# A change to a kernel

A Trainium2 kernel in raw Bass. Each change is traced through the code before it is run; then its result is given, and at the end why.

## The inputs

From the reference program:

~~~python
kernel_name = 'mk_adj_preln_d2_adj_r2_16781a'
_drawn_inputs = setup_inputs
def setup_inputs(seed: int=0):
    np.random.seed(seed)
    _w = jnp.asarray
    def _rec_inputs():
        import jax
        import jax.numpy as jnp
        _gk = jax.random.key(seed)
        x = -0.0002928 + 1 * jax.random.normal(jax.random.fold_in(_gk, 1), (4096, 256), jnp.float32)
        _a = jax.random.bernoulli(jax.random.fold_in(_gk, 2), 0.000976562, (4096, 4096))
        _af = _a.astype(jnp.float32)
        adj = _af
        return (x, adj)
    x, adj = _rec_inputs()
    def _L0_gnn_setup():
        import jax, jax.numpy as jnp
        import numpy as np
        N = 4096
        D_IN = 256
        D_OUT = 256
        NEG_BIG = -9000000000000000.0
        key = jax.random.key(seed)
        kx, ka, kw, kb, kn, ke = jax.random.split(key, 6)
        x = jax.random.normal(kx, (N, D_IN), dtype=jnp.float32)
        adj = (jax.random.uniform(ka, (N, N)) > 0.9).astype(jnp.float32)
        stdv = 1.0 / np.sqrt(D_OUT)
        weight = jax.random.uniform(kw, (D_IN, D_OUT), minval=-stdv, maxval=stdv, dtype=jnp.float32)
        bias = jax.random.uniform(kb, (D_OUT,), minval=-stdv, maxval=stdv, dtype=jnp.float32)
        node_w = jax.random.uniform(kn, (D_IN, 1), minval=-1.0, maxval=1.0, dtype=jnp.float32)
        stdv_e = 1.0 / np.sqrt(D_IN)
        edge_w = jax.random.uniform(ke, (D_IN, D_IN), minval=-stdv_e, maxval=stdv_e, dtype=jnp.float32)
        return {'x': x, 'adj': adj, 'weight': weight, 'bias': bias, 'node_w': node_w, 'edge_w': edge_w}
    _L0_gnn_all = _L0_gnn_setup()
    _L0_gnn_in = {k: v for k, v in _L0_gnn_all.items() if k in ('weight', 'bias', 'node_w', 'edge_w')}
    del _L0_gnn_all
    def _L1_gnn_setup():
        import jax, jax.numpy as jnp
        import numpy as np
        N = 4096
        DIN = 256
        DOUT = 256
        key = jax.random.key(seed)
        k1, k2, k3 = jax.random.split(key, 3)
        H_in = jax.random.normal(k1, (N, DIN), dtype=jnp.float32)
        u = jax.random.uniform(k2, (N, N), dtype=jnp.float32)
        upper = (u < 0.005).astype(jnp.float32)
        upper = jnp.triu(upper, k=1)
        A = upper + upper.T
        limit = np.sqrt(6.0 / (DIN + DOUT)).astype(np.float32)
        W = jax.random.uniform(k3, (DIN, DOUT), dtype=jnp.float32, minval=-limit, maxval=limit)
        return {'H_in': H_in, 'A': A, 'W': W}
    _L1_gnn_all = _L1_gnn_setup()
    _L1_gnn_in = {k: v for k, v in _L1_gnn_all.items() if k in ('W',)}
    del _L1_gnn_all
    return {'x': x, 'adj': adj, 'L0_gnn_weight': _L0_gnn_in['weight'], 'L0_gnn_bias': _L0_gnn_in['bias'], 'L0_gnn_node_w': _L0_gnn_in['node_w'], 'L0_gnn_edge_w': _L0_gnn_in['edge_w'], 'L1_gnn_W': _L1_gnn_in['W']}
def setup_inputs(seed=0):
    import zlib
    import numpy as np
    out = dict(_drawn_inputs(seed))
    spreads = {}
    factors = {'L0_gnn_weight': 8.0, 'L0_gnn_node_w': 8.0, 'L0_gnn_edge_w': 8.0}
    for name, (base, spread) in spreads.items():
        noise = np.random.default_rng([zlib.crc32(name.encode()), seed]).standard_normal(out[name].shape)
        drawn = base * np.exp(spread * noise) if base else spread * noise
        out[name] = jnp.asarray(drawn.astype(out[name].dtype))
    for name, factor in factors.items():
        out[name] = (out[name] * factor).astype(out[name].dtype)
    return out
~~~

## The kernel

This version passes the check below. Parts that the changes do not touch are left out, as marked.

~~~python
from contextlib import ExitStack
import concourse.bass as bass
from concourse import mybir
F32 = mybir.dt.float32
BF16 = mybir.dt.bfloat16
I32 = mybir.dt.int32
U32 = mybir.dt.uint32
ALU = mybir.AluOpType
ACT = mybir.ActivationFunctionType
AX = mybir.AxisListType
P = 128
N = 4096
D = 256
T = N // P
# ... lines 15 to 43 left out
BATCH = 2
NB = T // BATCH
LB = 8
CH = KD + 1
SLOTS = 6
RING = 6
LEAD = 3
ABUF = 3
ADIAG = 3
OFTEN = 3
GRP = 8
GROUPS = [(0, 8), (8, 15), (15, 22), (22, 30), (30, 32)]
# ... lines 56 to 63 stand in the diff
    def by(self, ins):
        return ins.then_inc(self.sem, 1)
    def wait(self, eng, t, k=None):
        eng.wait_ge(self.sem, t * self.per + (self.per if k is None else k))
def edge_path(nc, block, signals, flagged, flag, x, adj, w0, bias, node_w, edge_w, w1, out, table0, table1):
    adj_t = adj.rearrange("(t p) n -> t p n", p=P)
    x_t = x.rearrange("(t p) d -> p t d", p=P)
    t0_t = table0[0:N, :].rearrange("(t p) d -> p t d", p=P)
    t1_t = table1[0:N, :].rearrange("(t p) d -> p t d", p=P)
    out_t = out.rearrange("(t p) d -> t p d", p=P)
    ctx = ExitStack()
    with ctx:
# ... lines 76 to 83 left out
        X = sb("X", [P, T, D])
# ... lines 85 to 100 left out
        VE = sb("VE", [P, GRP, 2])
        RT2 = sb("RT2", [P, GRP, 2])
        VE0 = sb("VE0", [P, T // GRP, GRP])
        SQ0 = sb("SQ0", [P, T // GRP, GRP])
# ... lines 105 to 113 left out
        BIAS = sb("BIAS", [P, D])
# ... lines 115 to 118 left out
        ident = sb("ident", [P, P])
        below = sb("below", [P, P])
        epos = sb("epos", [P, W2 * P])
        ones = sb("ones", [P, P])
# ... lines 123 to 156 left out
        st = sb("st", [P, 2, 6])
        junk = sb("junk", [P, N // 2], BF16)
        JF = junk[:].bitcast(F32)
        EW = JF[:, 0:KC * D].rearrange("p (c n) -> p c n", c=KC)
        EWT = JF[:, KC * D:].rearrange("p (c n) -> p c n", c=KC)
        zs = sb("zs", [P, 8])
        badm, badn = DIST[:, 0, 0:T], DIST[:, 1, 0:T]
        bC = [bank("code0"), bank("code1")]
        bL, bG, bB, bW, bZ, bO = (bank(n) for n in ("lists", "g_rows", "by_row", "at_edges", "z", "o"))
        PL = bL[:, 0:LO + 1 + L]
# ... lines 167 to 173 stand in the diff
        OT = JF.rearrange("p (b d) -> p b d", b=4)[:, 2:4, :]
        AF = A[:].rearrange("p b n -> p (b n)")
        fresh = [0]
        def af(n):
            fresh[0] += n
            assert fresh[0] <= ABUF * N
            return AF[:, fresh[0] - n:fresh[0]]
        MK = af(T * L2).rearrange("p (t k) -> p t k", t=T)
        CUM2 = af(T * L2).rearrange("p (t k) -> p t k", t=T)
        VAL2 = af(T * L2).rearrange("p (t k) -> p t k", t=T)
# ... lines 184 to 202 left out
        in_x = [sem(f"x_in{i}") for i in range(T // GRP)]
# ... lines 204 to 210 left out
        h0, xb, turned0, ht0, g_ps, g_sb, logit = (sig(n) for n in ("h0", "x_plus_bias", "h0_turned", "h0T_kept", "g_product", "g_kept", "node_logit"))
        stored0 = [sem(f"table0_stored{i}") for i in range(T // GRP)]
        node = sem("node_softmax_steps")
        code, top8, cleared, found, checked = sig("coded"), sig("top8"), sig("top8_cleared"), sig("found"), sig("squares_summed", 2)
        dec = Signal(sem("decoded"), 12 + BATCH)
        count, nbrd, half = sig("counted"), sig("nbr_direct"), sig("half")
        prefix, place = sig("prefix"), Signal(sem("placed"), 3)
        dist, rmat, listed = sig("distance"), sig("rows_matrix"), sig("listed")
        match, jr, nbr, row, rtm = (sig(n) for n in ("match", "nbr_summed", "nbr", "edge_row", "edge_matrix"))
# ... lines 220 to 224 left out
        zt_ps, zt_sb, o_ps, x1, stat1, aggr1 = (sig(n) for n in ("z_product", "z_kept", "o_product", "x1", "stats1", "means1"))
# ... lines 226 to 231 left out
        halves2 = sig("halves_added", 2)
        row2, negc2 = sig("rows_listed2"), sig("centres2")
        gd = [sem(f"direct_gathered{i}") for i in range(DRING)]
        gc = [sem(f"chunk_gathered{i}") for i in range(CRING)]
        stored1 = [sem("table1_stored_first"), sem("table1_stored_last")]
        gsoon = sem("soon_gathered")
        end_d, end_p = sem("flag_dve"), sem("flag_turned")
        ysum, yd, turned1, y_ps, y_sb, o1_ps, o1_sb, o_add = (sig(n) for n in ("direct_summed", "y_summed", "y_turned", "y_product", "y_kept", "o1_product", "o1_kept", "o1_added"))
        stored = [sem(f"out_stored{i}") for i in range(2)]
# ... lines 241 to 251 stand in the diff
            for i in range(NGRP):
                g = slice(i * GRP, (i + 1) * GRP)
                sp.dma_start(X[:, g, :], x_t[:, g, :]).then_inc(in_x[i], 16)
                if i == 0:
                    sp.dma_start(NW[:], node_w.rearrange("n o -> o n").broadcast_to([P, D])).then_inc(in_n, 16)
                    sp.dma_start(BIAS[:], bias.rearrange("(o n) -> o n", o=1).broadcast_to([P, D])).then_inc(in_n, 16)
            def load(t):
                if t >= ABUF:
                    code.wait(sp, t - ABUF)
# ... lines 261 to 267 left out
            for i in range(NGRP):
                h0.wait(sp, (i + 1) * GRP - 1)
                sp.dma_start(t0_t[:, i * GRP:(i + 1) * GRP, :], G[:, i * GRP:(i + 1) * GRP, 0:D]).then_inc(stored0[i], 16)
# ... lines 271 to 280 left out
        def _(g):
# ... lines 282 to 291 left out
            for i in range(NGRP):
# ... lines 293 to 326 left out
        def _(v):
# ... lines 328 to 330 left out
            V.memset(ones[:], 1.0).then_inc(c_dve, 1)
# ... lines 332 to 336 left out
            V.tensor_scalar(ident[:], col1[:], par1[:], None, ALU.is_equal).then_inc(c_dve, 1)
            V.tensor_scalar(below[:], col1[:], par1[:], None, ALU.is_gt).then_inc(c_dve, 1)
            V.tensor_scalar(LST[:, :, L2], tile1[:], par1[:], None, ALU.add).then_inc(c_dve, 1)
            v.wait_ge(edge_prod, 1)
            V.tensor_copy(JF[:, KC * D:], bZ[:]).then_inc(edge_prod, 1)
            def v_stat(t):
                if t % GRP == 0:
                    v.wait_ge(in_x[t // GRP], 16)
                stat0.by(V.bn_stats(st[:, t % 2, :], X[:, t, :]))
                stat0.wait(v, t)
                aggr0.by(V.bn_aggr(MV[:, t, :], st[:, t % 2, :]))
            def roots0(i):
                gs = slice(i * GRP, (i + 1) * GRP)
# ... lines 350 to 353 left out
            def keep_ht(t):
                turned0.wait(v, t)
                if t >= 2:
                    g_ps.wait(v, t - 2)
                ht0.by(V.tensor_copy(HT[:, t % 2].rearrange("p c n -> p (c n)"), turned_in(t)))
# ... lines 359 to 369 left out
            def decode(b):
                ts = slice(b * BATCH, (b + 1) * BATCH)
                ls = slice(b * BATCH % LB, b * BATCH % LB + BATCH)
# ... lines 373 to 375 left out
                found.wait(v, ts.stop - 1)
# ... lines 377 to 389 left out
                dec.by(V.tensor_scalar(VAL[:, ts, :], WB[:, :, 0:L], float(BLK), None, ALU.is_ge))
# ... lines 391 to 393 left out
                if ts.stop > LB:
                    smask.wait(v, ts.stop - 1 - LB)
                dec.by(V.tensor_scalar(PEN[:, ls, :], VAL[:, ts, :], NEG_BIG, -NEG_BIG, ALU.mult, ALU.add))
                step(8 + BATCH)
                dec.by(V.scalar_tensor_tensor(LST[:, ts, L2 + 1:L2 + 1 + L], EI[:], -1.0, WN[:], ALU.mult, ALU.add))
                dec.by(V.reduce_sum(DEG[:, ts], VAL[:, ts, :], AX.X))
                for j in range(BATCH):
                    t = b * BATCH + j
                    ins = V.tensor_tensor_scan(CUM[:, t % LB, :], VAL[:, t, KD:L], VAL[:, t, KD:L], 0.0, ALU.add, ALU.bypass)
                ins.then_inc(count.sem, 1)
                step(10 + BATCH)
                dec.by(V.tensor_tensor(DV[:], LST[:, ts, L2 + 1:L2 + 1 + KD], VAL[:, ts, 0:KD], ALU.mult))
                count.wait(v, b)
                half.by(V.tensor_scalar(HALF[:, ts], CUM[:, ls, LO - 1], 0.5, -0.5, ALU.mult, ALU.add))
                step(12 + BATCH)
                nbrd.by(V.tensor_scalar(NBR[:, ts, 0:KD], DV[:], float(BASE), float(N), ALU.add, ALU.min))
            def positions(b):
                ts = slice(b * BATCH, (b + 1) * BATCH)
                ls = slice(b * BATCH % LB, b * BATCH % LB + BATCH)
                prefix.wait(v, b)
                place.by(V.tensor_tensor(PLC[:], CUM[:, ls, :], PFX.unsqueeze(2).broadcast_to([P, BATCH, LO]), ALU.add))
                half.wait(v, b)
                place.by(V.scalar_tensor_tensor(NEGC[:, ts], PFX, -1.0, HALF[:, ts], ALU.mult, ALU.subtract))
                place.wait(v, b, 1)
                place.by(V.tensor_tensor(LST[:, ts, L2 - LO:L2], PLC[:], VAL[:, ts, KD:L], ALU.mult))
            def rows_matrix(t):
                dist.wait(v, t)
                if t >= RING:
                    wt_ps.wait(v, t - RING)
                rmat.by(V.tensor_scalar(R[:, t % RING, :], DIST[:, t % 2, :], HALF[:, t:t + 1], None, ALU.is_le))
            def matches(t):
                listed.wait(v, t)
                match.by(V.tensor_scalar(MAT[:, t % RING, :], PL[:, 0:LO], par1[:], None, ALU.is_equal))
                row.by(V.tensor_scalar(ROW[:, t:t + 1], PL[:, LO:LO + 1], -float(t * P), None, ALU.add))
            def neighbours(t):
                match.wait(v, t)
                jr.by(V.tensor_tensor_reduce(out=tl[:], in0=PL[:, LO + 1 + KD:], in1=MAT[:, t % RING, :], scale=1.0, scalar=0.0,
                                             op0=ALU.mult, op1=ALU.add, accum_out=js[:]))
            def last_neighbour(t):
                jr.wait(v, t)
                nbr.by(V.tensor_scalar(NBR[:, t, KD:CH], js[:], float(BASE), float(N), ALU.add, ALU.min))
            def edge_matrix(t, signal):
                row.wait(v, t)
                signal.by(V.tensor_scalar(RT[:, t % RING, :], col1[:], ROW[:, t:t + 1], None, ALU.is_equal))
            def direct_score(t, k):
# ... lines 439 to 446 left out
                score.by(V.tensor_tensor_reduce(out=prod[:, n % 2], in0=G[:, t, 0:D], in1=HJ[:, t % SLOTS, k, :], scale=1.0, scalar=0.0,
                                                op0=ALU.mult, op1=ALU.add, accum_out=SD[:, t % RING, k:k + 1]))
            def edge_score(t):
# ... lines 450 to 452 left out
                score.by(V.tensor_tensor_reduce(out=prod[:, n % 2], in0=bG[:, 0:D], in1=HJ[:, t % SLOTS, KD, :], scale=1.0, scalar=0.0,
                                                op0=ALU.mult, op1=ALU.add, accum_out=SO[:, t % 2:t % 2 + 1]))
# ... lines 455 to 463 left out
            def row_max(t):
                smask.wait(v, t)
                smax.by(V.tensor_reduce(MS[:, t % 2:t % 2 + 1], SR[:, t % 2, :], AX.X, ALU.min))
            def diagonal(t, k):
# ... lines 468 to 471 left out
                diag.by(V.tensor_scalar(DG[:, t % 2, k, :], ident[:], EX[:, t % 2, k:k + 1], None, ALU.mult))
            def edge_weight(t):
                wt_ps.wait(v, t)
                wedge.by(V.tensor_tensor_reduce(out=tl[:], in0=WT, in1=MAT[:, t % RING, :], scale=1.0, scalar=0.0,
                                                op0=ALU.mult, op1=ALU.add, accum_out=WE[:, t % 2:t % 2 + 1]))
            def weighted_matrix(t):
                wedge.wait(v, t)
                diag.by(V.tensor_scalar(DG[:, t % 2, KD, :], RT[:, t % RING, :], WE[:, t % 2:t % 2 + 1], None, ALU.mult))
            def inverse(t):
                expd.wait(v, t)
# ... lines 482 to 493 stand in the diff
                stat1.by(V.bn_stats(st[:, t % 2, :], X[:, t, :]))
            def means1(t):
                stat1.wait(v, t)
                aggr1.by(V.bn_aggr(MV[:, t, :], st[:, t % 2, :]))
            def norm_a(i):
                a, b = GROUPS[i]
                aggr1.wait(v, b - 1)
                V.tensor_scalar_add(VE[:, 0:b - a, 0], MV[:, a:b, 1], EPS)
                ve1.by(V.tensor_scalar_add(VE[:, 0:b - a, 1], DEG[:, a:b], 1.0))
# ... lines 503 to 511 left out
            def variance0(i):
                aggr0.wait(v, (i + 1) * GRP - 1)
                ve0.by(V.tensor_scalar_add(VE0[:, i, :], MV[:, i * GRP:(i + 1) * GRP, 1], EPS))
            for i in range(NGRP):
                for t in range(i * GRP, (i + 1) * GRP):
                    v_stat(t)
                    if i >= 1 and t % GRP == 1:
                        roots0(i - 1)
                variance0(i)
                if i == 0:
                    v.wait_ge(edge_prod, 3)
                    V.tensor_copy(MZ[:].rearrange("p c n -> p (c n)"), bO[:]).then_inc(edge_prod, 1)
                    for k in range(NBLK):
                        ins = V.tensor_scalar(POW[:, k, :], ident[:], float(BLK << k), None, ALU.mult)
                    ins.then_inc(c_pow, 1)
            roots0(NGRP - 1)
            def node_logit(t):
                h0.wait(v, t)
                if t == 0:
                    v.wait_ge(in_n, 32)
                    v.wait_ge(zero_in, 32)
                    v.wait_ge(c_hj, 1)
                if t >= 2:
# ... lines 535 to 540 stand in the diff
                rest(n)
            decode(0)
            positions(0)
            top(2)
# ... lines 545 to 575 stand in the diff
                checked.wait(v, T - 1)
                p_dve.by(V.memset(MK, 1.0))
                p_dve.by(V.memset(SX[:, 0:1], 0.0))
                p_dve.by(V.memset(JS2, 0.0))
                p_dve.by(V.tensor_copy(L16[:, :, L2], par1[:].broadcast_to([P, T])))
                step(1)
                p_dve.by(V.memset(MK[:, :, 0], 0.0))
                p_dve.by(V.tensor_copy(VAL2[:, :, 0:L2 - 1], VAL[:, :, K2:]))
                p_dve.by(V.memset(VAL2[:, SOON:, L2 - 1], 0.0))
                p_dve.by(V.memset(E0[:, SOON:], 1.0))
# ... lines 586 to 589 left out
                p_dve.by(V.tensor_tensor_scan(CUM2.rearrange("p t k -> p (t k)"), MK.rearrange("p t k -> p (t k)"),
                                              VAL2.rearrange("p t k -> p (t k)"), 0.0, ALU.mult, ALU.add))
                step(12)
                p_dve.by(V.tensor_scalar(HALF2, CUM2[:, :, L2 - 1], 0.5, -0.5, ALU.mult, ALU.add))
            def stream_b():
                step = lambda k: p_dve.wait(v, 0, k)
                v.wait_ge(p_ps, 1)
                p_dve.by(V.tensor_tensor_scan(SX[:, 1:], TOT2, mark2[:], 0.0, ALU.add, ALU.max))
                step(14)
                p_dve.by(V.tensor_tensor(RS2, PFX2, SX[:, 0:T], ALU.add))
# ... lines 600 to 603 left out
                p_dve.by(V.tensor_tensor(PLC2, CUM2, BASE2.unsqueeze(2).broadcast_to([P, T, L2]), ALU.add))
                negc2.by(V.scalar_tensor_tensor(NEGC2, BASE2, -1.0, HALF2, ALU.mult, ALU.subtract))
                p_dve.by(V.tensor_scalar(L16[:, :, L2 + 1:], LST[:, :, L2 + 1 + K2:], float(BASE - MIDDLE), None, ALU.add))
# ... lines 607 to 614 left out
            def lists2(t):
# ... lines 616 to 618 left out
                lst2.by(V.tensor_tensor(MAT2[:, 0:n, :], pl[:, :, 0:L2], eabs[:, 0:n].unsqueeze(2).broadcast_to([P, n, L2]), ALU.is_equal))
# ... lines 620 to 625 left out
                lst2.by(V.reduce_sum(js2[:, 0:n], TL2[:, 0:n, :], AX.X))
                lst2.wait(v, t, 3)
                lst2.by(V.tensor_tensor(JS2[:, l:l + n], JS2[:, l:l + n], js2[:, 0:n], ALU.add))
                lst2.wait(v, t, 4)
                acc2.by(V.tensor_scalar(NBR2[:, l:l + n], JS2[:, l:l + n], float(MIDDLE), None, ALU.add))
            def edges2(t):
# ... lines 632 to 635 left out
                rt2.by(V.tensor_tensor(RT2S[:, t % 2, 0:n * P].rearrange("p (c n) -> p c n", c=n), col1[:].unsqueeze(1).broadcast_to([P, n, P]),
                                       ROW2[:, t % RROWS, 0:n].unsqueeze(2).broadcast_to([P, n, P]), ALU.is_equal))
            def flag_rows():
                checked.wait(v, T - 1)
                V.tensor_reduce(badn, SQ[:], AX.X, ALU.add).then_inc(end_d, 1)
# ... lines 641 to 645 left out
                V.scalar_tensor_tensor(badm, badn, float(P - 1), badm, ALU.is_gt, ALU.max).then_inc(end_d, 1)
                v.wait_ge(end_d, 4)
                V.tensor_tensor(badn, SX[:, 1:], mark2[:], ALU.subtract).then_inc(end_d, 1)
                v.wait_ge(end_d, 5)
                V.scalar_tensor_tensor(badn, badn, float(SLACK2), badm, ALU.is_gt, ALU.max).then_inc(end_d, 1)
                v.wait_ge(end_d, 6)
                V.reduce_max(zs[:, 6:7], badn, AX.X).then_inc(end_d, 1)
            def flag_all():
                v.wait_ge(end_p, 1)
                V.reduce_max(zs[0:1, 7:8], FROW, AX.X).then_inc(end_d, 1)
# ... lines 656 to 662 stand in the diff
                    matches(i)
                if c:
# ... lines 665 to 686 stand in the diff
                    edge_matrix(i, rtm)
                if w:
                    direct_score(i - 2, 3)
                if f:
                    top(i + LEAD)
                if w:
                    direct_score(i - 2, 4)
                if f:
# ... lines 695 to 709 stand in the diff
                if z:
                    attended(i - 5)
                if c:
                    inverse(i - 3)
                    edge_weight(i - 3)
                if z:
# ... lines 716 to 734 stand in the diff
                    if b == i - (5 if b < T else 4):
# ... lines 736 to 744 stand in the diff
                    stream_b()
                if i == T + 2:
                    flag_rows()
                if i == T + 4:
                    flag_all()
            edges2(0)
            rows2(AHEAD)
            h1.wait(v, T - 1)
            for t in range(T + 3):
                if t < T:
# ... lines 755 to 757 left out
                    halves2.by(V.scalar_tensor_tensor(YD[:, t % 2, :], EA[:, t % SOON, :], E0[:, t:t + 1], G[:, t, 0:D], ALU.mult, ALU.add))
                    halves2.by(V.tensor_tensor(YA[:, t % 2, :], HJF[:, t % DRING * (K2 - 1), :], HJF[:, t % DRING * (K2 - 1) + 1, :], ALU.add))
                if 0 <= t - 3 < T:
# ... lines 761 to 764 left out
                    o_add.by(V.tensor_tensor(OT[:, n % 2, :], Y2[:, n % 2, :], X[:, n, :], ALU.add))
                if t < T:
                    halves2.wait(v, t)
                    ysum.by(V.tensor_tensor(YD[:, t % 2, :], YA[:, t % 2, :], YD[:, t % 2, :], ALU.add))
# ... lines 769 to 774 left out
                if t < T:
# ... lines 776 to 779 left out
                    yd.by(V.tensor_tensor(YS[:, t % 2, :], bY[t % 2][:, 0:D], YD[:, t % 2, :], ALU.add))
        @block.scalar
        def _(a):
# ... lines 783 to 789 left out
            def g_keep(t):
                g_ps.wait(a, t)
                a.wait_ge(stored0[t // GRP], 16)
                logit.wait(a, t)
                g_sb.by(S_.copy(G[:, t, :], PP))
            def distance(t):
                place.wait(a, t // BATCH, 2)
                if t >= 2:
                    rmat.wait(a, t - 2)
                dist.by(S_.activation(DIST[:, t % 2, :], epos[:, 0:P], ACT.Abs, bias=NEGC[:, t:t + 1]))
# ... lines 800 to 814 left out
            def diagonal(t, k):
# ... lines 816 to 819 left out
                diag_a.by(S_.activation(DG[:, t % 2, k, :], ident[:], ACT.Relu, scale=EX[:, t % 2, k:k + 1]))
# ... lines 821 to 825 left out
            def next_h(t):
# ... lines 827 to 829 left out
                h1.by(S_.activation(G[:, t, 0:D], X[:, t, :], ACT.Relu, bias=NEGM[:, t:t + 1], scale=RSTD[:, t:t + 1]))
# ... lines 831 to 835 left out
            S_.copy(HJ[:].rearrange("p s c d -> p (s c) d"), prod[:, 0:1, :].broadcast_to([P, SLOTS * CH, D])).then_inc(c_hj, 1)
            for i in range(NGRP):
                ve0.wait(a, i)
                sq0.by(S_.activation(SQ0[:, i, :], VE0[:, i, :], ACT.Sqrt))
                negm0.wait(a, i)
                for t in range(i * GRP, (i + 1) * GRP):
                    h0.by(S_.activation(G[:, t, 0:D], X[:, t, :], ACT.Relu, bias=NEGM[:, t:t + 1], scale=RSTD[:, t:t + 1]))
            squared = 0
            def squares_next(k):
                nonlocal squared
                for _ in range(min(k, 2 * T - squared)):
                    squares(squared // 2, squared % 2)
# ... lines 848 to 874 stand in the diff
                    if made < ready:
                        next_h(made)
                        made += 1
                for n, (b, e) in enumerate(GROUPS):
                    if e == i - 4:
                        while made < ready:
                            next_h(made)
                            made += 1
                        ve1.wait(a, n)
# ... lines 884 to 906 left out
        def _(pe):
            MM = nc.tensor.matmul
            pe.wait_ge(c_dve, 7)
            pe.wait_ge(in_e, 16)
            for k in range(KC):
                for d in range(KC):
                    mm = nc.tensor.transpose(bZ[:, d * D + k * P:d * D + (k + 1) * P], EW[:, k, d * P:(d + 1) * P], ident[:])
            mm.then_inc(edge_prod, 1)
            pe.wait_ge(edge_prod, 2)
            for k in range(KC):
                for d in range(KC):
                    mm = MM(bO[:, k * D:(k + 1) * D], EWT[:, d, k * P:(k + 1) * P], EWT[:, d, :], start=d == 0, stop=d == KC - 1)
            mm.then_inc(edge_prod, 1)
            pe.wait_ge(edge_prod, 4)
            pe.wait_ge(in_n, 32)
            pe.wait_ge(c_pow, 1)
            def turn0(t):
# ... lines 924 to 930 stand in the diff
                turned0.by(mm)
            def product0(t):
                ht0.wait(pe, t)
                if t >= 1:
                    g_sb.wait(pe, t - 1)
                for c in range(KC):
                    mm = MM(PP, HT[:, t % 2, c, :], MZ[:, c, :], start=c == 0, stop=c == KC - 1)
                g_ps.by(mm)
            def codes(t):
# ... lines 940 to 942 left out
                MM(bC[t % 2][:, 0:BLK], ones_row[:], iota_row[:], start=True, stop=False)
                for k in range(NBLK):
                    mm = MM(bC[t % 2][:, 0:BLK], POW[:, k, :], AH[:, t % ABUF, (NBLK - 1 - k) * BLK:(NBLK - k) * BLK], start=False, stop=k == NBLK - 1)
                code.by(mm)
            def prefixes(b):
                count.wait(pe, b)
                if b >= 1:
                    row.wait(pe, b * BATCH - 1)
                    jr.wait(pe, b * BATCH - 1)
                prefix.by(MM(PFX, below[:], CUM[:, b * BATCH % LB:b * BATCH % LB + BATCH, LO - 1], start=True, stop=True))
            def to_edges2(t):
# ... lines 954 to 959 left out
                for k in range(HIGH2[t] - LOW2[t] + 1):
                    mm = MM(PL2[t % 2][:, k, :], R2[:, t % 2, k * P:(k + 1) * P], L16[:, t, :], start=True, stop=True)
                listed2.by(mm)
            def to_edges(t):
                rmat.wait(pe, t)
                place.wait(pe, t // BATCH)
                if t >= 1:
                    row.wait(pe, t - 1)
                    jr.wait(pe, t - 1)
                listed.by(MM(PL, R[:, t % RING, :], LST[:, t, L2 - LO:L2 + 1 + L], start=True, stop=True))
            def g_edges(t):
                g_sb.wait(pe, t)
                if t >= 1:
                    score.wait(pe, t - 1)
                gexp.by(MM(bG[:, 0:D], R[:, t % RING, :], G[:, t, 0:D], start=True, stop=True))
            def by_row(t):
                scm.wait(pe, t)
                rtm.wait(pe, t)
                if t >= 1:
                    smask.wait(pe, t - 1)
                    wedge.wait(pe, t - 1)
                srow.by(MM(BR, RT[:, t % RING, :], SM[:, t % 2, :], start=True, stop=True))
            def to_weights(t):
                expd.wait(pe, t)
                if t >= 1:
                    wedge.wait(pe, t - 1)
                wt_ps.by(MM(WT, R[:, t % RING, :], EX[:, t % 2, KD:L], start=True, stop=True))
            def weighted(t):
                diag.wait(pe, t)
                diag_a.wait(pe, t)
                if t >= 1:
                    zt_sb.wait(pe, t - 1)
                for d in range(KC):
                    for c in range(CH):
                        mm = MM(bZ[:, d * P:(d + 1) * P], HJ[:, t % SLOTS, c, d * P:(d + 1) * P], DG[:, t % 2, c, :], start=c == 0, stop=c == CH - 1)
# ... lines 995 to 1021 stand in the diff
                if i == T:
                    p_dve.wait(pe, 0, 12)
                    MM(TOT2, ones[:], CUM2[:, :, L2 - 1], start=True, stop=True)
                    MM(PFX2, below[:], CUM2[:, :, L2 - 1], start=True, stop=True).then_inc(p_ps, 1)
                if 0 <= i - 2 < T:
# ... lines 1027 to 1040 stand in the diff
                if 0 <= i - 4 < T:
                    weighted(i - 4)
                if 0 <= i - 3 < T and i >= T:
                    to_weights(i - 3)
                if 0 <= i - 2 < T:
                    by_row(i - 2)
                if 0 <= i - T - 1 < AHEAD:
                    to_edges2(i - T - 1)
                if i == T + 3:
                    pe.wait_ge(end_d, 7)
                    MM(FROW, zs[:, 6:7], ident[:], start=True, stop=True).then_inc(end_p, 1)
            def gathered_sum(t):
# ... lines 1053 to 1055 left out
                for c in range(LOW2[t], HIGH2[t] + 1):
                    pe.wait_ge(gc[c % CRING], 16 * (c // CRING + 1))
                    k = c - LOW2[t]
                    mm = MM(bY[t % 2][:, 0:D], RT2S[:, t % 2, k * P:(k + 1) * P], HJF[:, DRING * (K2 - 1) + c % CRING, :], start=c == LOW2[t], stop=c == HIGH2[t])
                y_ps.by(mm)
            def turn1(t):
# ... lines 1062 to 1064 left out
                for c in range(KC):
                    mm = nc.tensor.transpose(bT[t % 2][:, c * P:(c + 1) * P], YS[:, t % 2, c * P:(c + 1) * P], ident[:])
                turned1.by(mm)
            def convolved(t):
# ... lines 1069 to 1071 left out
                for d in range(KC):
                    mm = MM(bP[t % 2][:, 0:D], ZT[:, t % 2, d, :], W1[:, d, :], start=d == 0, stop=d == KC - 1)
# ... lines 1074 to 1094 left out
def general_path(nc, block, flagged, flag, x, adj, w0, bias, node_w, edge_w, w1, out, table):
# ... lines 1096 to 1098 left out
    with ExitStack() as ctx:
# ... lines 1100 to 1105 left out
        X = sb("X", [P, T, D])
# ... lines 1107 to 1109 left out
        S = sb("S", [P, N])
# ... lines 1111 to 1115 left out
        BIAS = sb("BIAS", [P, D])
        ident = sb("ident", [P, P])
# ... lines 1118 to 1144 left out
        def layernorm(v, ch, t, src, act_sem, act_at):
            ch.link(v, t, nc.vector.tensor_scalar_mul(xc[:], src, 1.0))
            ch.link(v, t, nc.vector.reduce_sum(c1(0), xc[:], AX.X))
            ch.link(v, t, nc.vector.tensor_scalar_mul(c1(1), c1(0), -1.0 / D))
            ch.link(v, t, nc.vector.tensor_scalar_add(xc[:], xc[:], c1(1)))
            ch.link(v, t, nc.vector.tensor_tensor_reduce(out=tmp[:, 0:D], in0=xc[:], in1=xc[:], scale=1.0, scalar=0.0,
                                                         op0=ALU.mult, op1=ALU.add, accum_out=c1(2)))
            ch.link(v, t, nc.vector.tensor_scalar(c1(3), c1(2), 1.0 / D, EPS, ALU.mult, ALU.add))
# ... lines 1153 to 1156 left out
        def _(sp):
            sp.wait_ge(flagged, 1)
            wanted = sp.value_load(flag[0:1, 0:1])
            with sp.If(wanted > 0):
# ... lines 1161 to 1167 left out
                sp.dma_start(X[:], x.rearrange("(t p) d -> p t d", p=P)).then_inc(g_in, 16)
                for dst, src in ((W0, w0), (EW, edge_w), (W1, w1)):
                    sp.dma_start(dst[:], src.rearrange("(c p) n -> p c n", p=P)).then_inc(g_in, 16)
                with nc.allow_non_contiguous_dma(reason="256 values of the node weights"):
                    sp.dma_start(NW[:], node_w.rearrange("(c p) o -> p (c o)", p=P)).then_inc(g_in, 16)
                sp.dma_start(BIAS[:], bias.rearrange("(o n) -> o n", o=1).broadcast_to([P, D])).then_inc(g_in, 16)
# ... lines 1174 to 1189 left out
        def _(g):
            g.wait_ge(flagged, 1)
            wanted = g.value_load(flag[0:1, 0:1])
            with g.If(wanted > 0):
                g.sem_inc(g_begin, 1)
                g.wait_ge(g_begin, 5)
                g.memset(ident[:], 0.0).then_inc(g_id, 1)
                g.wait_ge(g_id, 1)
                g.affine_select(out=ident[:], in_=ident[:], compare_op=ALU.not_equal, fill=1.0, base=0,
# ... lines 1199 to 1202 left out
                g.partition_all_reduce(c1(10), c1(9), P, bass.bass_isa.ReduceOp.add).then_inc(g_pool, 1)
            g.nop()
        @block.vector
        def _(v):
            v.wait_ge(flagged, 1)
            wanted = v.value_load(flag[0:1, 0:1])
            with v.If(wanted > 0):
# ... lines 1210 to 1213 left out
                with v.Fori(0, T) as t:
                    ch.n = 0
                    layernorm(v, ch, t, X[:, t, :], asem[0], t * A1 + 1)
# ... lines 1217 to 1221 left out
                ch.link(v, 0, nc.vector.reduce_max(c1(6), Z[:], AX.X))
# ... lines 1223 to 1229 left out
                with v.Fori(0, T) as t:
# ... lines 1231 to 1233 left out
                    ch.link(v, t, nc.vector.reduce_sum(c1(12), AT[:], AX.X))
                    for c in range(NS):
                        cs = slice(c * SC, (c + 1) * SC)
# ... lines 1237 to 1239 left out
                        ch.link(v, t, nc.vector.scalar_tensor_tensor(S[:, cs], tmp[:], NEG_BIG, S[:, cs], ALU.add, ALU.add))
                    ch.link(v, t, nc.vector.reduce_max(c1(6), S[:], AX.X))
# ... lines 1242 to 1247 left out
                    ch.link(v, t, nc.vector.scalar_tensor_tensor(tmp[:, 0:D], psO[:, 0:D], c1(11), BIAS[:], ALU.mult, ALU.add))
                    ch.link(v, t, nc.vector.tensor_tensor(X[:, t, :], X[:, t, :], tmp[:, 0:D], ALU.add))
                    v.wait_ge(g_tab, t * 16 + 16)
                    layernorm(v, ch, t, X[:, t, :], asem[2], t * A2 + 10)
# ... lines 1252 to 1260 left out
                with v.Fori(0, T) as t:
                    ch.n = 0
                    v.wait_ge(psem[3], t * P3 + P3 + 16)
                    ch.link(v, t, nc.vector.tensor_tensor(xc[:], psO[:, 0:D], SUP[:, t, :], ALU.add))
# ... lines 1265 to 1267 left out
                    ch.link(v, t, nc.vector.scalar_tensor_tensor(hn[:], psQ[:, 0:D], 0.0, X[:, t, :], ALU.max, ALU.add))
# ... lines 1269 to 1304 left out
        def _(pe):
            pe.wait_ge(flagged, 1)
            wanted = pe.value_load(flag[0:1, 0:1])
            with pe.If(wanted > 0):
# ... lines 1309 to 1312 left out
                def turn(src):
                    for c in range(KC):
                        mm = nc.tensor.transpose(psT[0][:, c * P:(c + 1) * P], src[:, c * P:(c + 1) * P], ident[:])
# ... lines 1316 to 1329 left out
                def transposes(src, g):
                    for k in range(SC // P):
                        b = g * (SC // P) + k
                        mm = nc.tensor.transpose(psT[g % 2][:, k * P:(k + 1) * P], src[:, b * P:(b + 1) * P], ident[:])
# ... lines 1334 to 1404 left out
~~~

## The check

Each version is built for the chip and then run in the instruction-level simulator with its race detector on. The run must end, and the outputs must be finite and agree with the reference within bounds. A version can fail by a data race, a semaphore race, a deadlock, NaN or inf, wrong values, a read of memory that it has not written, or a refusal by the build. The simulator fills memory that was never written with NaN and refuses most reads of bytes that still belong to an earlier tile.

## Change 1, to the kernel above

~~~diff
--- before.py
+++ after.py
@@ -56,8 +56,8 @@
 SOON = 20
 FREE = GROUPS[2][1] * P
 BASE = (135 + NBLK - 1) * BLK
-FIRST, THREE = 3, 4
-ZTURN = 4
+PRE, FIRST, THREE = 6, 3, 4
+EARLY = PRE + FIRST * THREE
 class Signal:
     def __init__(self, sem, per=1):
         self.sem, self.per = sem, per
@@ -167,7 +167,7 @@
         WT, BR = bW[:, 0:LO], bW[:, 64:64 + LO]
         PFX = bL[:, 256:256 + BATCH]
         FROW = bL[0:1, 384:384 + P]
-        ZROW, ZALL, ZSUM = bO[0:1, 0:P], bO[:, 264:265], bO[:, 272:273]
+        ZROW, ZALL, ZSUM = FROW, bL[:, 264:265], bL[:, 272:273]
         TP, PP = [b[:, 0:D] for b in (bZ, bO, bB)], bB[:, D:2 * D]
         bT, bP, bY = (bZ, bW), (bO, bB), (bG, bL)
         YD, YS, Y2 = prod, C2, JF.rearrange("p (b d) -> p b d", b=4)[:, 0:2, :]
@@ -241,11 +241,11 @@
         NGRP = T // GRP
         def late(i):
             if i < THREE:
-                return range(FIRST * i, FIRST * i + FIRST)
-            t = i - THREE + FIRST * THREE
-            return range(t, min(t + 1, T))
+                return range(PRE + FIRST * i, PRE + FIRST * (i + 1))
+            t = EARLY + (i - THREE) // 2
+            return range(t, min(t + 1, T)) if i % 2 == 0 else range(0)
         def turned_in(t):
-            return TP[t % 2] if t < FIRST * THREE else TP[2]
+            return TP[t % 2] if t < EARLY else TP[2]
         @block.sync
         def _(sp):
             sp.dma_start(EW, edge_w.rearrange("(c p) n -> p c n", p=P)).then_inc(in_e, 16)
@@ -482,12 +482,14 @@
                 inv.by(V.reciprocal(rs[:, t % 4:t % 4 + 1], es[:, t % 4:t % 4 + 1]))
             def row_scale(t):
                 inv.wait(v, t)
+                if t == 0:
+                    v.wait_ge(node, 9)
                 rscale.by(V.tensor_tensor(rsn[:, t % 2:t % 2 + 1], rs[:, t % 4:t % 4 + 1], NATT[:, t:t + 1], ALU.mult))
             def attended(t):
                 o_ps.wait(v, t)
                 rscale.wait(v, t)
-                if t % GRP == 0:
-                    xb.wait(v, t // GRP)
+                if t % 4 == 0:
+                    xb.wait(v, t // 4)
                 x1.by(V.scalar_tensor_tensor(X[:, t, :], bO[:, 0:D], rsn[:, t % 2:t % 2 + 1], X[:, t, :], ALU.mult, ALU.add))
             def stats1(t):
                 x1.wait(v, t)
@@ -535,6 +537,11 @@
                     logit.wait(v, t - 2)
                 logit.by(V.tensor_tensor_reduce(out=prod[:, t % 2], in0=G[:, t, :], in1=NW[:], scale=1.0, scalar=0.0,
                                                 op0=ALU.mult, op1=ALU.add, accum_out=NL[:, t:t + 1]))
+            def lists(t):
+                matches(t)
+                neighbours(t)
+                last_neighbour(t)
+                edge_matrix(t, rtm)
             for n in range(BATCH):
                 top(n)
                 clear(n)
@@ -545,31 +552,38 @@
             rows_matrix(0)
             clear(2)
             rest(2)
-            for t in range(6):
+            rows_matrix(1)
+            for t in range(PRE):
+                node_logit(t)
+            lists(0)
+            for k in range(PRE):
+                keep_ht(k)
+                for t in range(PRE + 4 * k, min(PRE + 4 * k + 4, T)):
+                    node_logit(t)
+                if k == 0:
+                    lists(1)
+            for t in range(PRE + 4 * PRE, T):
                 node_logit(t)
             def add_bias(i):
+                ts = slice(4 * i, 4 * i + 4)
                 v.wait_ge(in_n, 32)
-                h0.wait(v, (i + 1) * GRP - 1)
-                xb.by(V.tensor_tensor(X[:, i * GRP:(i + 1) * GRP, :], X[:, i * GRP:(i + 1) * GRP, :],
-                                      BIAS[:].unsqueeze(1).broadcast_to([P, GRP, D]), ALU.add))
-            def node_max(i, k):
-                if i == ZTURN and k == 0:
+                h0.wait(v, 4 * i + 3)
+                xb.by(V.tensor_tensor(X[:, ts, :], X[:, ts, :], BIAS[:].unsqueeze(1).broadcast_to([P, 4, D]), ALU.add))
+            def node_step(i):
+                if i == 0:
                     logit.wait(v, T - 1)
                     V.reduce_max(zs[:, 0:1], NL[:], AX.X).then_inc(node, 1)
-                if i == ZTURN and k == 1:
+                if i == 1:
                     v.wait_ge(node, 2)
                     V.reduce_max(zs[0:1, 1:2], ZROW, AX.X).then_inc(node, 1)
-                if i == ZTURN and k == 2:
+                if i == 2:
                     v.wait_ge(node, 4)
                     V.tensor_scalar_mul(zs[:, 2:3], ZALL, -1.0).then_inc(node, 1)
-            def node_scale(i, k):
-                if i == ZTURN + 1 and k == 0:
+                if i == 4:
                     v.wait_ge(node, 7)
                     V.reciprocal(zs[:, 5:6], ZSUM).then_inc(node, 1)
-                if i == ZTURN + 1 and k == 1:
                     v.wait_ge(node, 8)
                     V.tensor_scalar_mul(NATT[:], NATT[:], zs[:, 5:6]).then_inc(node, 1)
-                    v.wait_ge(node, 9)
             def stream():
                 step = lambda k: p_dve.wait(v, 0, k)
                 code.wait(v, T - 1)
@@ -656,7 +670,10 @@
                 v.wait_ge(end_d, 8)
                 V.tensor_copy(flag[0:1, :], zs[0:1, 7:8]).then_inc(flagged, 1)
             for i in range(T + 6):
-                f, u, w, c, z = i + LEAD < T, i < T, 0 <= i - 2 < T, 0 <= i - 3 < T, 0 <= i - 5 < T
+                f, u, w, c, z = i + LEAD < T, 2 <= i < T, 0 <= i - 2 < T, 0 <= i - 3 < T, 0 <= i - 5 < T
+                if i == 1:
+                    positions(1)
+                    rows_matrix(2)
                 if c:
                     mask(i - 3)
                 if u:
@@ -665,22 +682,18 @@
                     row_max(i - 3)
                 if u:
                     neighbours(i)
-                node_max(i, 0)
-                node_scale(i, 0)
                 if 0 <= i - T - 2 < AHEAD:
                     lists2(i - T - 2)
                 if w:
                     direct_score(i - 2, 0)
                 if u:
                     last_neighbour(i)
-                node_scale(i, 1)
                 if z:
                     row_scale(i - 5)
-                for t in late(i)[0:2]:
+                for t in late(i)[0:2 if i else 3]:
                     keep_ht(t)
                 if w:
                     direct_score(i - 2, 1)
-                node_max(i, 1)
                 if w:
                     direct_score(i - 2, 2)
                 if u:
@@ -695,15 +708,14 @@
                     clear(i + LEAD)
                 if w:
                     edge_score(i - 2)
-                if i % BATCH == BATCH - 1 and i + 1 < T:
+                if i > 1 and i % BATCH == BATCH - 1 and i + 1 < T:
                     positions((i + 1) // BATCH)
                 if w:
                     place_score(i - 2)
-                node_max(i, 2)
                 for k in range(ADIAG, KD):
                     if c:
                         diagonal(i - 3, k)
-                for t in late(i)[2:3]:
+                for t in late(i)[2:3] if i else ():
                     keep_ht(t)
                 if f:
                     rest(i + LEAD)
@@ -716,19 +728,16 @@
                     stats1(i - 5)
                 if c:
                     weighted_matrix(i - 3)
-                for t in late(i)[3:4]:
-                    keep_ht(t)
-                if i + 1 < T:
+                if 1 < i < T - 1:
                     rows_matrix(i + 1)
                 if z:
                     means1(i - 5)
-                for t in late(i)[4:]:
-                    keep_ht(t)
                 for n, (_, b) in enumerate(GROUPS):
                     if b == i - 4:
                         norm_a(n)
-                if i % 4 == 0 and 0 <= i // 4 - 1 < NGRP:
-                    add_bias(i // 4 - 1)
+                node_step(i)
+                if i < T // 4:
+                    add_bias(i)
                 if 0 <= i - T - 1 < AHEAD:
                     rows2(i - T - 1)
                 for n, (_, b) in enumerate(GROUPS):
@@ -736,9 +745,6 @@
                         norm_b(n)
                 if f and (i + LEAD) % BATCH == BATCH - 1:
                     decode((i + LEAD) // BATCH)
-                if i < 2:
-                    for t in range(6 + 13 * i, 19 + 13 * i):
-                        node_logit(t)
                 if i == T - 1:
                     stream()
                 if i == T:
@@ -848,27 +854,38 @@
                     squared += 1
             squares_next(2)
             distance(0)
+            distance(1)
             squares_next(1)
+            for t in range(PRE):
+                g_keep(t)
+                if t % 2 == 0:
+                    squares_next(1)
             def node_exp(i):
-                if i == ZTURN:
+                if i == 3:
                     a.wait_ge(node, 5)
                     S_.activation(NATT[:], NL[:], ACT.Exp, bias=zs[:, 2:3], accum_out=zs[:, 3:4]).then_inc(node, 1)
             made = 0
             ready = 0
             for i in range(T + 6):
-                squares_next(1)
+                if 1 <= i < 3:
+                    distance(i + 1)
                 if 0 <= i - 3 < T:
                     exponent(i - 3)
                     for k in range(ADIAG):
                         diagonal(i - 3, k)
-                if i < THREE:
+                if i == 0:
+                    for t in late(i):
+                        g_keep(t)
+                squares_next(1)
+                if 1 <= i < THREE:
                     g_keep(late(i)[0])
+                squares_next(1)
+                if 3 <= i < T - 1:
+                    distance(i + 1)
+                if i > 0:
+                    for t in late(i)[1 if i < THREE else 0:]:
+                        g_keep(t)
                 node_exp(i)
-                squares_next(2 if 4 <= i < 7 else 1)
-                if i + 1 < T:
-                    distance(i + 1)
-                for t in late(i)[1 if i < THREE else 0:]:
-                    g_keep(t)
                 if 0 <= i - 4 < T:
                     keep_z(i - 4)
                 for _ in range(3 if i + LEAD >= T else 1):
@@ -924,7 +941,7 @@
                 h0.wait(pe, t)
                 if t >= 2:
                     ht0.wait(pe, t - 2)
-                if t >= FIRST * THREE:
+                if t >= EARLY:
                     g_sb.wait(pe, t - 1)
                 for c in range(KC):
                     mm = nc.tensor.transpose(turned_in(t)[:, c * P:(c + 1) * P], G[:, t, c * P:(c + 1) * P], ident[:])
@@ -995,27 +1012,34 @@
                 zt_ps.by(mm)
             def attended(t):
                 zt_sb.wait(pe, t)
-                if t == 0:
-                    pe.wait_ge(node, 8)
-                else:
+                if t >= 1:
                     x1.wait(pe, t - 1)
                 for d in range(KC):
                     mm = MM(bO[:, 0:D], ZT[:, t % 2, d, :], W0[:, d, :], start=d == 0, stop=d == KC - 1)
                 o_ps.by(mm)
             for n in range(LEAD):
                 codes(n)
+            turn0(0)
+            turn0(1)
             prefixes(0)
+            to_edges(0)
+            to_edges(1)
+            for t in range(PRE):
+                product0(t)
+                if t + 2 < PRE:
+                    turn0(t + 2)
             for i in range(T + 6):
-                if i < T:
+                if i == 0:
+                    for t in late(i):
+                        turn0(t)
+                        product0(t)
+                if i == 1:
+                    prefixes(1)
+                if 2 <= i < T:
                     to_edges(i)
-                if i == ZTURN:
-                    pe.wait_ge(node, 1)
-                    MM(ZROW, zs[:, 0:1], ident[:], start=True, stop=True).then_inc(node, 1)
-                if i == ZTURN + 1:
-                    pe.wait_ge(node, 6)
-                    MM(ZSUM, ones[:], zs[:, 3:4], start=True, stop=True).then_inc(node, 1)
+                if i == 5:
                     pe.wait_ge(in_w, 32)
-                for t in late(i)[0:2]:
+                for t in late(i)[0:2] if i > 0 else ():
                     turn0(t)
                 if i + LEAD < T:
                     codes(i + LEAD)
@@ -1027,14 +1051,23 @@
                     g_edges(i - 2)
                 if 0 <= i - 3 < T and i < T:
                     to_weights(i - 3)
-                if i % BATCH == BATCH - 1 and i + 1 < T:
+                if i > 1 and i % BATCH == BATCH - 1 and i + 1 < T:
                     prefixes((i + 1) // BATCH)
-                if i == ZTURN:
+                if i in (1, 2, 4):
+                    row.wait(pe, i)
+                    jr.wait(pe, i)
+                if i == 1:
+                    pe.wait_ge(node, 1)
+                    MM(ZROW, zs[:, 0:1], ident[:], start=True, stop=True).then_inc(node, 1)
+                if i == 2:
                     pe.wait_ge(node, 3)
                     MM(ZALL, ones[0:1, :], zs[0:1, 1:2], start=True, stop=True).then_inc(node, 1)
+                if i == 4:
+                    pe.wait_ge(node, 6)
+                    MM(ZSUM, ones[:], zs[:, 3:4], start=True, stop=True).then_inc(node, 1)
                 if 0 <= i - 5 < T:
                     attended(i - 5)
-                for t in late(i):
+                for t in late(i) if i > 0 else ():
                     product0(t)
                     if t + 2 in late(i):
                         turn0(t + 2)
~~~

### Trace

**Step 1. Hunks in diff order.**
- Constants: `PRE, FIRST, THREE = 6, 3, 4`, `EARLY` = 18, `ZTURN` removed.
- `ZROW`, `ZALL` and `ZSUM` move from bank `bO` to bank `bL`, which also holds `PL` and `PFX`.
- `late`/`turned_in`: tiles 0–5 go to a prelude, and the rest are spread anew.
- `row_scale` waits `node` 9. `attended` waits `xb` in fours.
- Vector prelude: `rows_matrix(1)`, all `node_logit`, `lists(0)`, `lists(1)`, `keep_ht(0..5)`. `add_bias` in fours. `node_step` replaces `node_max`/`node_scale`.
- Vector loop: `u` starts at 2, `positions(1)` and `rows_matrix(2)` open trip 1, `node_step` closes each trip.
- Scalar: `distance(1)`, `g_keep(0..5)` and three `squares_next` calls early; loop reordered.
- `turn0`: `g_sb` wait from `EARLY`.
- PE: `attended(0)` loses `node` 8; new prelude; the Z matmuls sit at trips 1, 2 and 4 after `row.wait(pe, i)` and `jr.wait(pe, i)`.

**Step 2. Does `late` cover every tile once?** Trips 0–3 give 6–8, 9–11, 12–14, 15–17. Trip 4 gives 18, trip 5 nothing, trip 6 gives 19, and trip 30 gives 18 + 13 = 31. Trip 32 gives `range(32, 32)`, which is empty. With 0–5 in the prelude all 32 appear. Direct scores for tile t run at trip t + 2, later than each of these.

**Step 3. Does the prelude deadlock?** PE issues `turn0(0)`, `turn0(1)`, `prefixes(0)`, `to_edges(0)`, `to_edges(1)`. The last waits `row` and `jr` of tile 0. VectorE reaches `lists(0)` after `node_logit(0..5)`, which need only `h0`, and before `keep_ht(0)`. So `to_edges(1)` is met. `rows_matrix(1)` needs `dist` 1, from scalar `distance(1)` on `place` of batch 0. `product0(t)` waits `ht0(t)` and `g_sb(t-1)`; `keep_ht(k)` waits `g_ps(k-2)`; `g_keep(t)` waits `logit(t)`, which precedes it on VectorE. On trip 0, `codes(3)` follows `product0(8)`, which needs `ht0(8)`; VectorE takes `late(0)[0:3]` before `top(3)`. No cycle appears here.

**Step 4. Counts of `node`.** `node_step(0)` brings 1, ZROW 2, trip-1 max 3, ZALL 4, scale 5, scalar exp at trip 3 brings 6, ZSUM 7, reciprocal 8, multiply 9. Each wait asks for the value just before it. `row_scale(0)` runs at trip 5 with `v.wait_ge(node, 9)`. The values are right.

**Step 5. `attended(0)` without `node` 8: who else uses `bO`?** The Z tiles have left it. `TP[1]` is `bO`, last written by `turn0(17)` at trip 3, and `product0(17)` waits `ht0(17)`, the read. `attended(0)` comes at trip 5, ordered. `weighted(0)` into `bZ` at trip 4 is likewise behind `ht0(16)`. For `TP[2]` and `PP` in `bB`, `turn0(18)` waits `g_sb(17)`.

**Step 6. `xb` in fours.** `add_bias(i)` runs at trips 0–7 over tiles 4i to 4i+3 after `h0` of 4i+3. `attended(4k)` at trip 4k + 5 waits `xb` k. Covered for tile 0 and tile 28.

**Step 7. Scalar squares.** Six before the loop and two per trip give 64 after trip 28; `checked.wait(v, T - 1)` is in trip 31. The body of `squares` is left out, so its waits are not judged.

**Step 8. What does `bL` now carry at trip 1?** The columns do not overlap: `PFX` 256–257, `ZALL` 264, `ZSUM` 272, `ZROW` 384–511 on partition 0. The Trainium skill's PSUM page, however, states that a TensorE write and a VectorE read on the same bank and quadrant collide even at disjoint columns, with no arbitration. So readers and writers of `bL` need ordering by bank. `prefixes` and `to_edges` already wait `row` and `jr` in that manner.

PE trip 1: `prefixes(1)` writes `PFX` and signals. Then `turn0(9)`, `turn0(10)`, `codes(4)`, `row.wait(pe, 1)`, `jr.wait(pe, 1)`, `pe.wait_ge(node, 1)`, then the ZROW matmul. VectorE: `lists(1)` was in the prelude, `node_step(0)` ended trip 0, and trip 1 opens with `positions(1)`, which reads `PFX` twice after `prefix` 1. So `row` 1, `jr` 1 and `node` 1 all precede those two reads. Does anything make ZROW wait for them? `place` of batch 1 would, but its first PE wait is in `to_edges(2)` on trip 2. `turn0(9)` and `turn0(10)` wait `ht0` 7 and 8, from VectorE trip 0. The waits of `codes` are left out, but its inputs are adjacency tile 4 and bank `bC[0]`, not `positions`. On the printed lines the ZROW write to `bL` and the `PFX` reads are unordered.

**Step 9. Is the ZROW read itself protected?** `node_step(1)` runs `V.reduce_max(zs[0:1, 1:2], ZROW, AX.X)` at the end of VectorE trip 1. The next PE write to `bL` is `to_edges(2)` at the head of trip 2. It waits `rmat` 2 and `place` of batch 1 (both from the head of VectorE trip 1), and `row` 1 and `jr` 1 (from the prelude). Before it, `product0(11)` waits `ht0` 11, which comes from the middle of VectorE trip 1, and `g_sb` 10, which depends on earlier work. None follows the reduce. PE first waits `node` 3 at ZALL, after `to_edges(2)`. So `to_edges(2)` may write all of `PL` while VectorE reads `ZROW`, sharing quadrant 0 of the bank.

**Step 10. Trips 2 and 4.** ZALL is written after `row` 2 and `jr` 2, and `to_edges(2)` had waited `place` of batch 1, so that write is ordered. Its read in `node_step(2)` is after `rows_matrix(3)` on VectorE, while `to_edges(3)` on PE waits only `rmat` 3, `place` of batch 1, `row` 2 and `jr` 2. The same gap, on all four quadrants. The reciprocal of `ZSUM` at trip 4 against `to_edges(5)` has the same shape. Before the change these tiles were in `bO`, and `pe.wait_ge(node, 8)` held back its next writer; that wait is gone and no counterpart exists on `bL`.

**Step 11. Would values suffer otherwise?** Each of these matmuls is a single `start=True` group, so cleared bits harm no open sum, and no bytes overlap. The fault is ordering only.

**Step 12. Weighing.** Counts, tile coverage and the prelude's wait chains hold. The first unordered pair is the ZROW matmul against `positions(1)` reading `PFX`, followed by `to_edges(2)` against the ZROW reduce, then the ZALL and ZSUM reads. Overlap in time is not certain, but no semaphore orders the pairs. The forecast is a data race reported as a PSUM bank conflict on `bL`; the remaining doubt is whether accesses with disjoint bytes are flagged when they do not actually overlap.

Verdict before the run: it fails with a data race (chance of passing: 34 in 100).

### Result

The version failed with a data race.

~~~text
PsumBankConflict: PSUM bank conflict (core 0): PE WRITE(lists) and the earlier DVE READ(lists) both use PSUM bank 2, partitions 0-31, and nothing orders them: the earlier instruction is DVE instruction #275 and engine PE is only synchronized with DVE instructions through #270.
Prior Instruction I-1858 : DVE TensorScalarPtr wait:S[half]>=2 out=[dt.float32@NEGC_set+2:[[32, 128], [1, 2]]] in=[dt.float32@lists_set+256:[[512, 128], [1, 2]], -1, dt.float32@HALF_set+2:[[32, 128], [1, 2]]] op0=AluOpType.mult reverse0=False op1=AluOpType.subtract reverse1=False apply_transpose=False is_tensor_scalar_addr=False is_scalar_tensor_tensor=True is_tensor_tensor_scan=False negate_second_output=False  update:S[placed]++1
Current Instruction I-6785 :  PE Matmult wait:S[node_softmax_steps]>=1 out=[dt.float32@lists_set+384:[[512, 1], [1, 128]]] in=[dt.float32@ident_set:[[128, 128], [1, 128]], dt.float32@zs_set:[[8, 128], [1, 1]]] start_tensor_calc=True stop_tensor_calc=True tile_size=(128, 32) tile_position=(0, 0)  update:S[node_softmax_steps]++1
~~~

## Trying a fix

Step 8 found this fault: instruction I-6785 is the ZROW matmul, which waits only for `node` 1, and I-1858 is the NEGC read of `PFX` in `positions(1)`. PE is synchronized through DVE #270, short of #275. Steps 9 and 10 name the remaining unordered reads.

~~~diff
--- before.py
+++ after.py
@@ -1036,4 +1036,6 @@
                 if i == 1:
                     prefixes(1)
+                if i in (2, 3, 5):
+                    pe.wait_ge(node, {2: 3, 3: 5, 5: 8}[i])
                 if 2 <= i < T:
                     to_edges(i)
@@ -1058,4 +1060,5 @@
                     jr.wait(pe, i)
                 if i == 1:
+                    place.wait(pe, 1)
                     pe.wait_ge(node, 1)
                     MM(ZROW, zs[:, 0:1], ident[:], start=True, stop=True).then_inc(node, 1)
~~~

`place` of batch 1 follows both `PFX` reads, and `node` 3, 5 and 8 are the completions of the ZROW, ZALL and ZSUM reads, so every next PE write to `bL` is held. VectorE trips 1, 2 and 4 need no PE work from the following trip on the printed lines, so no cycle arises. Each later `node` increment follows the counted ones. The remaining risk is a fault hidden behind this one, in waits on left-out lines. Chance of passing: 72 in 100.

The patched version passed the check.

The run confirms that the patched version is free of the reported conflict and builds and ends; it was not run on a chip. The patch cures the fault: `PFX`, `ZROW`, `ZALL` and `ZSUM` stay in `bL`. PE now reaches `to_edges` of trips 2, 3 and 5 only after the VectorE reads of `ZROW`, `ZALL` and `ZSUM` in `node_step` of trips 1, 2 and 4. The hunks were not tested separately. "Waits only for `node` 1" holds for the matmul itself; `row.wait(pe, i)` and `jr.wait(pe, i)` also precede it.

## Why change 1 failed

The deciding rule is in the PSUM page and in the message: accesses by two engines to one bank and 32-partition quadrant need ordering, even at disjoint columns. Before the change, the Z matmuls in `bO` were ordered by their own `node` waits, and `pe.wait_ge(node, 8)` held the next writer, `attended(0)`.

A chip would be harmed if the two overlap in time: by the page it does not arbitrate, raises `PSUM_COLLISION`, and colliding reads mostly return wrong data. That overlap was not run.

The trace in hindsight. The forecast was right, and step 8 decided it. Four side remarks are false, without effect on the verdict. In steps 1, 8 and 9 `node_step` does not end the trip: in trip 0 `add_bias(0)` and `decode(1)` follow it, in trip 1 `add_bias(1)` does, and `prefixes(1)` waits for the `count` that `decode(1)` signals. In step 3 the `node_logit` calls need more than `h0`: `node_logit(0)` also waits `in_n`, `zero_in` and `c_hj`.

Step 12's doubt, whether disjoint bytes are flagged without overlap, is settled: the message objects to missing order alone. Step 8 left open the unseen waits of `codes`; the sync point #270 shows that they did not order the pair. Step 11's "no bytes overlap" rests on the unprinted `LO` and `L`; step 7 left the body of `squares` unjudged.

The further faults of steps 9 and 10, the `ZROW`, `ZALL` and `ZSUM` reads against `to_edges`, are not named in the message. The patched version orders them by the waits for `node` 3, 5 and 8; no run showed them.

To carry over. When a change moves small PSUM tiles into a bank that other instructions use, list every reader and writer of that bank and quadrant on the other engines, and find the wait, or the chain of waits, that orders each pair, even at disjoint columns. Waits on some of a bank's readers, here `row` and `jr` of tile 1, do not cover a reader that comes after them on its engine, here the `PFX` reads of `positions(1)`, which signal `place`.
